# A change to a kernel

A Trainium2 kernel in raw Bass. Each change is traced through the code before it is run; then its result is given, and at the end why.

## The inputs

The reference program's inputs, by name, type and shape:

~~~text
L0_attn_x: float32 [2, 1024, 128]
L0_attn_W_attn: float32 [128, 384]
L0_attn_b_attn: float32 [384]
L0_attn_W_proj: float32 [128, 128]
L0_attn_b_proj: float32 [128]
L0_ffn_Wqkv: float32 [6, 128, 3072]
L0_ffn_q_scale: float32 [6, 64]
L0_ffn_k_scale: float32 [6, 64]
L0_ffn_Wo: float32 [6, 1024, 128]
L0_ffn_ln_g: float32 [6, 128]
L0_ffn_ln_b: float32 [6, 128]
L0_ffn_W1: float32 [6, 128, 682]
L0_ffn_b1: float32 [6, 682]
L0_ffn_W2: float32 [6, 341, 128]
L0_ffn_b2: float32 [6, 128]
~~~

## The kernel

This version passes the check below. Parts that the changes do not touch are left out, as marked.

~~~python
import concourse.bass as bass
from concourse import mybir
from contextlib import ExitStack
B, N, C, P = 2, 1024, 128, 128
TILES = B * N // P
PER_SEQ = N // P
DEPTH, HEADS, WIN = 6, 16, 32
D = 64
DA = C // HEADS
INNER = HEADS * D
FF = int(C * 4 * 2 / 3)
KEYS = WIN + P
FF_CHUNKS = [(0, 128), (128, 128), (256, FF - 256)]
CHUNKS = HEADS // 2
SUPER = 4
SUPERS = TILES // SUPER
HB = 8 * D
PAR = 9
EPS = 1e-5
class Stage:
    def __init__(self, first):
        self.first = first
        self.K = DA if first else D
        self.half = 8 * self.K
    def heads(self, c):
        if self.first:
            return 0, [(2 * c, 2 * c), (2 * c + 1, 2 * c + 1)]
        return 64 * (c % 2), [(g, 2 * g + c % 2) for g in (2 * (c // 2), 2 * (c // 2) + 1)]
    def column(self, head):
        return (head % 8) * self.K
def turn(t, c, opening):
    return t * 10 + (c - (0 if opening else 1) if c < 3 else c if c < 7 else 8)
def out_turn(t, half, closing):
    return t * 10 + (7 if half == 0 else 9 if closing else 12)
QK_AT, V_AT = [0, 1, 2, 4], [3, 5]
PROJECT = {0: 0, 1: 1, 3: 2, 4: 3, 5: 4, 7: 5}
SQUARE = {0: 0, 1: 1, 3: 2, 5: 3}
ROTARY = {1: 0, 2: 1, 4: 2, 6: 3}
VALUES = {4: 0, 7: 1}
LATE = (3, 7)
HEADS_T = {3: 0, 5: 1, 7: 2}
FIRST, LAYER = Stage(True), Stage(False)
def build(nc, x, Wa, ba, Wp, bp, Wqkv, Wo, scales, W1, W2, par, rope, ident, identb, mask, select, out):
    f32, bf16 = mybir.dt.float32, mybir.dt.bfloat16
    ALU, ACT, AX = mybir.AluOpType, mybir.ActivationFunctionType, mybir.AxisListType
    ctx = ExitStack()
    with ctx:
        def sb(name, shape, dt=f32):
            return ctx.enter_context(nc.sbuf_tensor(name, shape, dt))
        def sem(name):
            return ctx.enter_context(nc.semaphore(name))
        x_nat = sb("x_nat", [P, TILES, C])
        y_nat = sb("y_nat", [P, TILES, C])
        ln_nat = sb("ln_nat", [P, TILES, C])
        xA = sb("xA", [C, TILES + 1, P + 1])
        xB = sb("xB", [C, TILES + 1, P + 1])
        wa = sb("wa", [C, 3 * C])
        wp = sb("wp", [C // 2, 2, C])
        bias_a = sb("bias_a", [P, 3 * C])
        bias_p = sb("bias_p", [P, C])
        wqkv = sb("wqkv", [C, 3 * INNER])
        wo = sb("wo", [P, CHUNKS, C])
        w1 = sb("w1", [C, 2 * FF])
        w2 = sb("w2", [P, 3, C])
        vec = sb("vec", [P, PAR])
        scl = sb("scl", [P, 4, D])
        rope0 = sb("rope0", [P, 4, PER_SEQ, D])
        ropeL = sb("ropeL", [P, 4, TILES, D])
        idf = sb("idf", [P, P])
        idb = sb("idb", [P, P], mybir.dt.uint16)
        sel = sb("sel", [P, HEADS])
        shared = sb("shared", [P, 2 * HEADS * KEYS])
        kEach = shared[:, :].rearrange("p (a h k) -> p a h k", a=2, h=HEADS)
        msk = sb("msk", [P, TILES, KEYS], mybir.dt.uint16)
        follows = sb("follows", [P, TILES])
        half_neg = sb("half_neg", [P, TILES])
        xs = sb("xs", [C, 2, P])
        sq = sb("sq", [P, 2, HB])
        n2 = sb("n2", [P, 2, 8])
        n2c = sb("n2c", [P, 2, 8])
        rn = sb("rn", [P, 2, 8])
        tc_ = sb("tc_", [P, 2, HB])
        ts_ = sb("ts_", [P, 2, HB])
        tsum = sb("tsum", [P, 2, HB])
        w_nat = sb("w_nat", [P, 2, HB])
        qT = sb("qT", [P, 2, 8, P])
        kT = sb("kT", [P, 2, 8, KEYS])
        v = sb("v", [P, 2, INNER])
        vprev = sb("vprev", [WIN, 2, INNER])
        nmax = sb("nmax", [P, 2, HEADS])
        prob = sb("prob", [P, 2, 2, KEYS])
        lsum = sb("lsum", [P, 2, HEADS])
        linv = sb("linv", [P, 2, HEADS])
        pT = sb("pT", [P, 2, 2, P])
        pTprev = sb("pTprev", [WIN, 2, 2, WIN])
        o_nat = sb("o_nat", [P, 2, HB])
        oT = sb("oT", [P, 2, HB])
        xf = sb("xf", [C, 2, SUPER, P])
        xn = sb("xn", [P, SUPER, C])
        xnT = sb("xnT", [C, 2, SUPER * P])
        gl = sb("gl", [P, 2, SUPER * P])
        hid = shared[:, 0:2 * 3 * SUPER * P].rearrange("p (a i q) -> p a i q", a=2, i=3)
        stats = sb("stats", [P, TILES, 6])
        mv = sb("mv", [P, TILES, 2])
        veps = sb("veps", [P, TILES])
        rstd = sb("rstd", [P, TILES])
        bank = [ctx.enter_context(nc.psum_tensor(f"bank{i}", [P, 512], f32)) for i in range(8)]
        PJ, SB, PT, OB, TP, YB = bank[0:2], bank[2:4], bank[4], bank[5], bank[6], bank[7]
        phase = sem("phase")
        x_loaded, c_loaded = sem("x_loaded"), sem("c_loaded")
        scl_loaded, qkv_loaded, wo_loaded = sem("scl_loaded"), sem("qkv_loaded"), sem("wo_loaded")
        ffn_loaded = sem("ffn_loaded")
        edge = sem("edge")
        init_done = sem("init_done")
        rope_ready = sem("rope_ready")
        xs_ready = sem("xs_ready")
        pj_ready = sem("pj_ready")
        pj_act = sem("pj_act")
        pj_dve = sem("pj_dve")
        n2_ready = sem("n2_ready")
        pool_step = sem("pool_step")
        w_ready = sem("w_ready")
        tp_full, tp_free = sem("tp_full"), sem("tp_free")
        prev_ready = sem("prev_ready")
        s_ready = sem("s_ready")
        max_ready = sem("max_ready")
        p_ready = sem("p_ready")
        pt_full, pt_free = sem("pt_full"), sem("pt_free")
        pv_done = sem("pv_done")
        linv_ready = sem("linv_ready")
        o_evac = sem("o_evac")
        wo_done = sem("wo_done")
        y_free = sem("y_free")
        a_qkv = sem("a_qkv")
        k_each = sem("k_each")
        a_pj = sem("a_pj")
        ln_step, ln_pow = sem("ln_step"), sem("ln_pow")
        lnT_full, lnT_free = sem("lnT_full"), sem("lnT_free")
        f_x, f_t1, f_st, f_eps, f_pow, f_xn, f_t2, f_xnT = (sem(n) for n in (
            "f_x", "f_t1", "f_st", "f_eps", "f_pow", "f_xn", "f_t2", "f_xnT"))
        f_gate, f_act, f_up, f_hid, f_down, f_out = (sem(n) for n in (
            "f_gate", "f_act", "f_up", "f_hid", "f_down", "f_out"))
        out_ready, out_stored = sem("out_ready"), sem("out_stored")
        CONSTS = 16 * 9
        def at_least(eng, s, value):
            if not (isinstance(value, int) and value <= 0):
                eng.wait_ge(s, value)
        def begin(eng, k):
            at_least(eng, phase, 4 * k)
        def end(eng):
            eng.drain().then_inc(phase, 1)
        T1, T2, GATE, UP, DOWN = bank[0:2], bank[6], bank[2:4], bank[4:6], bank[7]
        def tiles(eng, tile, close, base):
            tile(base, 0, 0, True, False)
            tile(base + 1, 1, 1, False, False)
            with eng.Fori(1, TILES // 2 - 1) as i:
                tile(base + i * 2, i * 2, 0, False, False)
                tile(base + i * 2 + 1, i * 2 + 1, 1, False, False)
            tile(base + TILES - 2, TILES - 2, 0, False, False)
            tile(base + TILES - 1, TILES - 1, 1, False, True)
            close(base + TILES - 1, TILES - 1, 1)
        block = ctx.enter_context(nc.Block())
        @block.sync
        def _(eng):
            for s in range(SUPERS):
                eng.dma_start(x_nat[:, s * SUPER:(s + 1) * SUPER, :],
                              x[s * SUPER * P:(s + 1) * SUPER * P, :].rearrange("(t p) c -> p t c", p=P)
                              ).then_inc(x_loaded, 16)
            for dst, src in ((idf[:, :], ident), (idb[:, :], identb), (wa[:, :], Wa), (wp[:, :, :], Wp.rearrange("(h p) c -> p h c", h=2)),
                             (bias_a[:, :], ba), (bias_p[:, :], bp), (msk[:, :, :], mask),
                             (rope0[:, :, :, :], rope), (sel[:, :], select)):
                eng.dma_start(dst, src).then_inc(c_loaded, 16)
            for l in range(DEPTH):
                if l:
                    eng.wait_ge(rope_ready, 4 * l)
                eng.dma_start(scl[:, :, :], scales[l, :, :, :]).then_inc(scl_loaded, 16)
                if l:
                    eng.wait_ge(pj_ready, 6 * TILES * l)
                eng.dma_start(wqkv[:, :], Wqkv[l, :, :]).then_inc(qkv_loaded, 16)
                if l:
                    eng.wait_ge(wo_done, 2 * TILES * (l + 1))
                eng.dma_start(wo[:, :, :], Wo[l, :, :].rearrange("(i p) c -> p i c", p=P)).then_inc(wo_loaded, 16)
                if l:
                    eng.wait_ge(f_out, SUPERS * l)
                eng.dma_start(w1[:, :], W1[l, :, :]).then_inc(ffn_loaded, 16)
                eng.dma_start(w2[:, :, :], W2[l, :, :].rearrange("(i p) c -> p i c", p=P)).then_inc(ffn_loaded, 16)
                eng.dma_start(vec[:, :], par[l, :, :]).then_inc(ffn_loaded, 16)
            for s in range(SUPERS):
                eng.wait_ge(out_ready, s + 1)
                eng.dma_start(out[s * SUPER * P:(s + 1) * SUPER * P, :].rearrange("(t p) c -> p t c", p=P),
                              x_nat[:, s * SUPER:(s + 1) * SUPER, :]).then_inc(out_stored, 16)
            eng.wait_ge(out_stored, 16 * SUPERS)
        @block.gpsimd
        def _(eng):
            nc.gpsimd.memset(half_neg[:, :], -0.5).then_inc(init_done, 1)
            nc.gpsimd.memset(w_nat[:, :, :], 0.0).then_inc(init_done, 1)
            nc.gpsimd.memset(kT[:, :, :, :], 0.0).then_inc(init_done, 1)
            nc.gpsimd.memset(v[:, :, :], 0.0).then_inc(init_done, 1)
            nc.gpsimd.memset(xA[:, :, :], 0.0).then_inc(init_done, 1)
            nc.gpsimd.memset(xB[:, :, :], 0.0).then_inc(init_done, 1)
            nc.gpsimd.memset(o_nat[:, :, 0:P], 0.0).then_inc(init_done, 1)
            nc.gpsimd.memset(follows[:, :], 1.0).then_inc(init_done, 1)
            eng.wait_ge(init_done, 8)
            nc.gpsimd.memset(follows[:, 0:TILES:PER_SEQ], 0.0).then_inc(init_done, 1)
            eng.wait_ge(init_done, 9)
            def pow_rstd(k):
                eng.wait_ge(ln_step, 2 * k + 1)
                nc.gpsimd.tensor_tensor(rstd[:, :], veps[:, :], half_neg[:, :], ALU.pow).then_inc(ln_pow, 1)
            def rotate(q_idx):
                for j in range(4):
                    r, Q = j % 2, q_idx + j
                    eng.wait_ge(pj_dve, Q + 1)
                    nc.gpsimd.tensor_tensor(tsum[:, r, :], tc_[:, r, :], ts_[:, r, :], ALU.add)
                    nc.gpsimd.tensor_scalar(n2c[:, r, :], n2[:, r, :], 1e-24, None, ALU.max).then_inc(pool_step, 1)
                    eng.wait_ge(pool_step, 2 * Q + 1)
                    nc.gpsimd.tensor_tensor(rn[:, r, :], n2c[:, r, :], half_neg[:, 0:8], ALU.pow).then_inc(pool_step, 1)
                    eng.wait_ge(pool_step, 2 * Q + 2)
                    at_least(eng, tp_free, TILES + Q - 1)
                    nc.gpsimd.tensor_tensor(
                        w_nat[:, r, :].rearrange("p (h d) -> p h d", d=D), tsum[:, r, :].rearrange("p (h d) -> p h d", d=D),
                        rn[:, r, :].rearrange("p (h o) -> p h o", o=1).to_broadcast([P, 8, D]), ALU.mult).then_inc(w_ready, 1)
            pow_rstd(0)
            end(eng)
            begin(eng, 1)
            def split_keys(t, p):
                for c in range(CHUNKS):
                    if c == 0:
                        eng.wait_ge(tp_free, t + 1)
                        eng.wait_ge(prev_ready, t * 2 + 2)
                    nc.gpsimd.tensor_tensor(
                        kEach[:, p, 2 * c:2 * c + 2, :],
                        kT[:, p, 0, :].rearrange("p (o k) -> p o k", o=1).to_broadcast([P, 2, KEYS]),
                        sel[:, 2 * c:2 * c + 2].rearrange("p (h o) -> p h o", o=1).to_broadcast([P, 2, KEYS]),
                        ALU.mult).then_inc(k_each, 1)
            split_keys(0, 0)
            split_keys(1, 1)
            with eng.Fori(1, TILES // 2) as i:
                split_keys(i * 2, 0)
                split_keys(i * 2 + 1, 1)
            end(eng)
            begin(eng, 2)
            pow_rstd(1)
            pow_rstd(2)
            end(eng)
            begin(eng, 3)
            eng.wait_ge(c_loaded, CONSTS)
            with eng.Fori(0, DEPTH) as l:
                eng.wait_ge(scl_loaded, (l + 1) * 16)
                for k in range(4):
                    nc.gpsimd.tensor_tensor(
                        ropeL[:, k, :, :].rearrange("p (b t) d -> p b (t d)", b=B),
                        rope0[:, k, :, :].rearrange("p (o t) d -> p o (t d)", o=1).to_broadcast([P, B, PER_SEQ * D]),
                        ropeS(scl, k, P, B), ALU.mult).then_inc(rope_ready, 1)
                rotate(l * (TILES * 4))
                with eng.Fori(1, TILES) as n:
                    rotate((l * TILES + n) * 4)
                for s in range(SUPERS):
                    F = l * SUPERS + s
                    eng.wait_ge(f_eps, F + 1)
                    nc.gpsimd.tensor_tensor(rstd[:, 0:SUPER], veps[:, 0:SUPER], half_neg[:, 0:SUPER], ALU.pow
                                            ).then_inc(f_pow, 1)
            pow_rstd(3)
        @block.scalar
        def _(eng):
            def lnT(k):
                for s in range(SUPERS):
                    K = k * SUPERS + s
                    eng.wait_ge(lnT_full, K + 1)
                    src = bank[s][:, :].rearrange("p (t q) -> p t q", t=SUPER)
                    tl = slice(s * SUPER, (s + 1) * SUPER)
                    nc.scalar.activation(xA[:, tl, 1:P + 1], src, ACT.Copy)
                    for j in range(SUPER):
                        n = s * SUPER + j + 1
                        if n % PER_SEQ:
                            nc.scalar.activation(xA[:, n, 0:1], src[:, j, P - 1:P], ACT.Copy)
            def copy_input(n, p, shift):
                lo = C // 2
                nc.scalar.activation(xs[0:lo, p, :], xA[0:lo, n, 1:P + 1], ACT.Copy).then_inc(xs_ready, 1)
                a = 0 if shift else 1
                nc.scalar.activation(xs[lo:C, p, :], xA[lo:C, n, a:P + a], ACT.Copy).then_inc(xs_ready, 1)
            def shifted(l, s):
                lo, tl = C // 2, slice(s * SUPER, (s + 1) * SUPER)
                eng.wait_ge(y_free, (l + 1) * TILES + (s + 1) * SUPER)
                if s >= 2:
                    eng.wait_ge(edge, l + 1)
                    eng.wait_ge(f_t1, l * SUPERS + s - 1)
                nc.scalar.activation(xf[0:lo, s % 2, :, :], xB[0:lo, tl, 1:P + 1], ACT.Copy).then_inc(f_x, 1)
                nc.scalar.activation(xf[lo:C, s % 2, :, :], xB[lo:C, tl, 0:P], ACT.Copy).then_inc(f_x, 1)
            def exps(t, p, c, opening):
                st = stage[0]
                G, r = t * 8 + c, c % 2
                eng.wait_ge(max_ready, G + 1)
                at_least(eng, pt_full, (turn(t, c - 2, opening) if c >= 2 else turn(t - 1, c + 6, False)) + 1)
                for h, (g, head) in enumerate(st.heads(c)[1]):
                    last = nc.scalar.activation(
                        prob[:, r, h, :], SB[r][:, h * KEYS:(h + 1) * KEYS], ACT.Exp,
                        bias=nmax[:, p, 2 * c + h:2 * c + h + 1], accum_out=lsum[:, p, head:head + 1])
                last.then_inc(p_ready, 1)
            def square(t, j, fresh=False):
                J, Q = (t - TILES) * 6 + QK_AT[j], (t - TILES) * 4 + j
                eng.wait_ge(pj_ready, J + 1)
                if not (fresh and j < 2):
                    eng.wait_ge(n2_ready, Q - 1)
                nc.scalar.activation(sq[:, j % 2, :], PJ[QK_AT[j] % 2][:, :], ACT.Square).then_inc(pj_act, 1)
            def values(t, p, j):
                J = (t - TILES) * 6 + V_AT[j]
                eng.wait_ge(pj_ready, J + 1)
                eng.wait_ge(pv_done, (t - 1) * 8)
                eng.wait_ge(prev_ready, t * 2)
                nc.scalar.activation(v[:, p, j * HB:(j + 1) * HB], PJ[V_AT[j] % 2][:, :], ACT.Copy).then_inc(pj_act, 1)
            def heads_out_T(t, half, closing):
                eng.wait_ge(pt_full, out_turn(t, half, closing) + 1)
                at_least(eng, wo_done, (t - 1) * 2 + half + 1)
                rows, cols = (C // 2, P) if stage[0].first else (P, HB)
                nc.scalar.activation(oT[0:rows, half, 0:cols], PT[0:rows, 0:cols], ACT.Copy).then_inc(pt_free, 1)
            def heads_T(t, p, j):
                Q = TILES + (t - TILES) * 4 + j
                eng.wait_ge(tp_full, Q + 1)
                eng.wait_ge(s_ready, (t - 1) * 8)
                eng.wait_ge(prev_ready, t * 2)
                src = TP[:, :].rearrange("p (g q) -> p g q", g=4)
                g0 = 4 * (j // 2)
                dst = qT[:, p, g0:g0 + 4, :] if j % 2 == 0 else kT[:, p, g0:g0 + 4, WIN:KEYS]
                nc.scalar.activation(dst, src, ACT.Copy).then_inc(tp_free, 1)
            def heads_T_first(t, p):
                at_least(eng, s_ready, (t - 1) * 8)
                at_least(eng, prev_ready, t * 2)
                eng.wait_ge(tp_full, t + 1)
                nc.scalar.activation(qT[:, p, 0, :], TP[:, 0:P], ACT.Copy, scale=DA ** -0.5)
                nc.scalar.activation(kT[:, p, 0, WIN:KEYS], TP[:, P:2 * P], ACT.Copy).then_inc(tp_free, 1)
# ... lines 331 to 338 left out
            def tile_first(t, n, p, opening, closing):
                if not closing:
                    copy_input(n + 1, 1 - p, False)
                for c in range(CHUNKS):
                    if c < CHUNKS - 1:
                        exps(t, p, c + 1, opening)
                    elif not closing:
                        exps(t + 1, 1 - p, 0, False)
                    if c == 2 and not closing:
# ... lines 348 to 359 left out
            with eng.Fori(0, DEPTH) as l:
# ... lines 361 to 371 left out
                def tile(t, n, p, opening, closing):
                    if not closing:
                        copy_input(n + 1, 1 - p, True)
                    for c in range(CHUNKS):
                        if c < CHUNKS - 1:
                            exps(t, p, c + 1, opening)
                        elif not closing:
                            exps(t + 1, 1 - p, 0, False)
                        if c == 0 and opening:
# ... lines 381 to 394 left out
                def close(t, n, p):
                    shifted(l, 0)
                    shifted(l, 1)
                    heads_out_T(t, 1, True)
                tiles(eng, tile, close, t0)
                eng.wait_ge(ffn_loaded, (l + 1) * 48)
                def normed_T(s):
                    F = l * SUPERS + s
                    eng.wait_ge(f_t2, F + 1)
                    if s >= 2:
                        eng.wait_ge(f_up, (F - 1) * 3)
                    nc.scalar.activation(xnT[:, s % 2, :], T2[:, :], ACT.Identity, scale=vec[:, 0:1],
                                         bias=vec[:, 1:2]).then_inc(f_xnT, 1)
                def gate(s, i):
                    m = FF_CHUNKS[i][1]
                    k, r = (l * SUPERS + s) * 3 + i, (s * 3 + i) % 2
                    eng.wait_ge(f_gate, k + 1)
                    if s * 3 + i >= 2:
                        eng.wait_ge(f_hid, k - 1)
                    nc.scalar.activation(gl[0:m, r, :], GATE[r][0:m, :], ACT.Gelu,
                                         bias=vec[0:m, 5 + i:6 + i]).then_inc(f_act, 1)
# ... lines 416 to 426 left out
                eng.wait_ge(f_out, l * SUPERS + 2)
            for s in range(SUPERS):
                eng.wait_ge(lnT_full, 2 * SUPERS + s + 1)
                nc.scalar.activation(y_nat[:, s * SUPER:(s + 1) * SUPER, :],
                                     bank[s][:, :].rearrange("p (t q) -> p t q", t=SUPER), ACT.Copy
                                     ).then_inc(lnT_free, 1)
        @block.vector
        def _(eng):
            def norms(src, k, tl=range(TILES)):
                for n in tl:
                    last = nc.vector.bn_stats(stats[:, n, :], src[:, n, :])
                last.then_inc(f_st, 1)
                eng.wait_ge(f_st, fst[0])
                fst[0] += 1
                for n in tl:
                    last = nc.vector.bn_aggr(mv[:, n, :], stats[:, n, :])
                last.then_inc(f_st, 1)
                eng.wait_ge(f_st, fst[0])
                fst[0] += 1
                nc.vector.tensor_scalar(veps[:, :], mv[:, :, 1], EPS, None, ALU.add).then_inc(ln_step, 1)
                eng.wait_ge(ln_pow, k + 1)
                for n in tl:
                    last = nc.vector.tensor_scalar(ln_nat[:, n, :], src[:, n, :], mv[:, n, 0:1], rstd[:, n:n + 1],
                                                   ALU.subtract, ALU.mult)
                last.then_inc(ln_step, 1)
            fst = [1]
            def maxima(t, p, c):
                G, r = t * 8 + c, c % 2
                eng.wait_ge(s_ready, G + 1)
                if c == 0:
                    at_least(eng, p_ready, (t - 1) * 8)
                nc.vector.tensor_reduce(nmax[:, p, 2 * c:2 * c + 2],
                                        SB[r][:, 0:2 * KEYS].rearrange("p (h k) -> p h k", h=2),
                                        AX.X, ALU.max, negate=True).then_inc(max_ready, 1)
            def probs_T(t, c, opening):
                G, r = t * 8 + c, c % 2
                eng.wait_ge(pt_full, turn(t, c, opening) + 1)
                at_least(eng, pv_done, G - 1)
                nc.vector.tensor_copy(pT[:, r, :, :], PT[:, 0:2 * P].rearrange("p (h q) -> p h q", h=2))
                nc.vector.tensor_copy(pTprev[:, r, :, :],
                                      PT[0:WIN, 2 * P:2 * P + 2 * WIN].rearrange("p (h q) -> p h q", h=2)
                                      ).then_inc(pt_free, 1)
            def heads_out(t, p, half):
                H, w = t * 2 + half, stage[0].K
                eng.wait_ge(pv_done, t * 8 + 4 * half + 4)
                hs = slice(8 * half, 8 * half + 8)
                nc.vector.reciprocal(linv[:, p, hs], lsum[:, p, hs]).then_inc(linv_ready, 1)
                eng.wait_ge(linv_ready, H + 1)
                nc.vector.tensor_tensor(
                    o_nat[:, half, 0:w * 8].rearrange("p (h d) -> p h d", d=w),
                    OB[:, 0:w * 8].rearrange("p (h d) -> p h d", d=w),
                    linv[:, p, hs].rearrange("p (h o) -> p h o", o=1).to_broadcast([P, 8, w]),
                    ALU.mult).then_inc(o_evac, 1)
            def residual(t, n):
                eng.wait_ge(wo_done, t * 2 + 2)
                if stage[0].first:
                    nc.vector.tensor_tensor(y_nat[:, n, :], YB[:, 0:C], bias_p[:, :], ALU.add).then_inc(y_free, 1)
                else:
                    nc.vector.tensor_tensor(xB[:, n + 1, 0:1], YB[:, P - 1:P], xA[:, n, P:P + 1], ALU.add)
                    nc.vector.tensor_tensor(xB[:, n, 1:P + 1], YB[:, 0:P], xA[:, n, 1:P + 1], ALU.add
                                            ).then_inc(y_free, 1)
            def copy_prev(t, n, p):
                at_least(eng, s_ready, (t - 1) * 8)
                at_least(eng, pv_done, (t - 1) * 8)
                nc.vector.tensor_scalar(kT[:, p, :, 0:WIN], kT[:, 1 - p, :, P:KEYS], follows[:, bass.ds(n, 1)], None, ALU.mult).then_inc(prev_ready, 1)
                nc.vector.tensor_copy(vprev[:, p, :], v[P - WIN:P, 1 - p, :]).then_inc(prev_ready, 1)
            def rotary(t, n, j, fresh=False):
                i = t - TILES
                Q, r, pj = i * 4 + j, j % 2, PJ[QK_AT[j] % 2]
                eng.wait_ge(pj_act, i * 6 + QK_AT[j] + 1)
                if not (fresh and j < 2):
                    eng.wait_ge(w_ready, Q - 1)
                heads3 = "p (h d) -> p h d"
                nc.vector.tensor_reduce(n2[:, r, :], sq[:, r, :].rearrange(heads3, d=D), AX.X, ALU.add
                                        ).then_inc(n2_ready, 1)
                k = 2 * (j % 2)
                nc.vector.tensor_tensor(
                    tc_[:, r, :].rearrange(heads3, d=D), pj[:, :].rearrange(heads3, d=D),
                    ropeL[:, k, n, :].rearrange("p (o d) -> p o d", o=1).to_broadcast([P, 8, D]), ALU.mult)
                for a in range(2):
                    lo, hi = a * (D // 2), (1 - a) * (D // 2)
                    last = nc.vector.tensor_tensor(
                        ts_[:, r, :].rearrange(heads3, d=D)[:, :, lo:lo + D // 2],
                        pj[:, :].rearrange(heads3, d=D)[:, :, hi:hi + D // 2],
                        ropeL[:, k + 1, n, lo:lo + D // 2].rearrange("p (o d) -> p o d", o=1
                                                                     ).to_broadcast([P, 8, D // 2]), ALU.mult)
                last.then_inc(pj_dve, 1)
            def qkv_first(t, p):
                eng.wait_ge(a_pj, t + 1)
                at_least(eng, tp_free, t)
                at_least(eng, pv_done, (t - 1) * 8)
                at_least(eng, prev_ready, t * 2)
                nc.vector.tensor_tensor(w_nat[:, 0, 0:2 * C], PJ[0][:, 0:2 * C], bias_a[:, 0:2 * C], ALU.add
                                        ).then_inc(a_qkv, 1)
                nc.vector.tensor_tensor(v[:, p, 0:C], PJ[0][:, 2 * C:3 * C], bias_a[:, 2 * C:3 * C], ALU.add
                                        ).then_inc(a_qkv, 1)
            stage = [FIRST]
            eng.wait_ge(x_loaded, 16 * SUPERS)
            norms(x_nat, 0)
            end(eng)
            begin(eng, 1)
            eng.wait_ge(c_loaded, CONSTS)
            copy_prev(0, 0, 0)
            qkv_first(0, 0)
            maxima(0, 0, 0)
            maxima(0, 0, 1)
            def tile_first(t, n, p, opening, closing):
                for c in range(CHUNKS):
                    if c == 1 and not opening:
                        heads_out(t - 1, 1 - p, 1)
                    if c == 5:
                        heads_out(t, p, 0)
                    if c not in LATE:
                        probs_T(t, c, opening)
                    if c < CHUNKS - 2:
                        maxima(t, p, c + 2)
                    elif not closing:
                        maxima(t + 1, 1 - p, c + 2 - CHUNKS)
                    if c in LATE:
                        probs_T(t, c, opening)
                    if c == 1 and not closing:
                        qkv_first(t + 1, 1 - p)
                    if c == 3 and not closing:
                        eng.wait_ge(tp_free, t + 1)
                        eng.wait_ge(a_qkv, t * 2 + 2)
                        copy_prev(t + 1, n + 1, 1 - p)
                    if c == 4 and not opening:
                        residual(t - 1, n - 1)
            def close(t, n, p):
                heads_out(t, p, 1)
                residual(t, n)
            tiles(eng, tile_first, close, 0)
            end(eng)
            begin(eng, 2)
            norms(y_nat, 1)
            eng.wait_ge(ln_step, 4)
            for n in range(TILES):
                last = nc.vector.tensor_tensor(x_nat[:, n, :], x_nat[:, n, :], ln_nat[:, n, :], ALU.add)
            last.then_inc(f_st, 1)
            eng.wait_ge(f_st, fst[0])
            fst[0] += 1
            norms(x_nat, 2)
            end(eng)
            stage[0] = LAYER
            base_st = fst[0] - 1
            begin(eng, 3)
            with eng.Fori(0, DEPTH) as l:
                t0 = TILES + l * TILES
                eng.wait_ge(rope_ready, l * 4 + 4)
                rotary(t0, 0, 0, True)
                rotary(t0, 0, 1, True)
                copy_prev(t0, 0, 0)
                rotary(t0, 0, 2, True)
                maxima(t0, 0, 0)
                maxima(t0, 0, 1)
                rotary(t0, 0, 3, True)
                def tile(t, n, p, opening, closing):
                    for c in range(CHUNKS):
                        if c == 1 and not opening:
# ... lines 586 to 590 left out
                        if c < CHUNKS - 2:
                            maxima(t, p, c + 2)
                        elif not closing:
                            maxima(t + 1, 1 - p, c + 2 - CHUNKS)
                        if c in LATE:
# ... lines 596 to 604 left out
                def norm_stats(s):
                    F = l * SUPERS + s
                    eng.wait_ge(f_t1, F + 1)
                    for j in range(SUPER):
                        last = nc.vector.bn_stats(stats[:, j, :], T1[s % 2][:, j * C:(j + 1) * C])
                    eng.drain()
                    for j in range(SUPER):
                        last = nc.vector.bn_aggr(mv[:, j, :], stats[:, j, :])
                    last.then_inc(f_st, 1)
                    eng.wait_ge(f_st, F + 1 + base_st)
                    nc.vector.tensor_scalar(veps[:, 0:SUPER], mv[:, 0:SUPER, 1], EPS, None, ALU.add).then_inc(f_eps, 1)
                def norm(s):
                    F = l * SUPERS + s
                    eng.wait_ge(f_pow, F + 1)
                    if s:
                        eng.wait_ge(f_t2, F)
                    for j in range(SUPER):
                        last = nc.vector.tensor_scalar(xn[:, j, :], T1[s % 2][:, j * C:(j + 1) * C], mv[:, j, 0:1],
                                                       rstd[:, j:j + 1], ALU.subtract, ALU.mult)
                    last.then_inc(f_xn, 1)
                def hidden(s, i):
                    m = FF_CHUNKS[i][1]
                    k, r = (l * SUPERS + s) * 3 + i, (s * 3 + i) % 2
                    eng.wait_ge(f_act, k + 1)
                    eng.wait_ge(f_up, k + 1)
                    nc.vector.scalar_tensor_tensor(hid[0:m, s % 2, i, :], UP[r][0:m, :], vec[0:m, 2 + i:3 + i],
                                                   gl[0:m, r, :], ALU.add, ALU.mult).then_inc(f_hid, 1)
                def output(s):
                    eng.wait_ge(f_down, l * SUPERS + s + 1)
                    y4 = DOWN[:, :].rearrange("p (t q) -> p t q", t=SUPER)
                    t4 = slice(s * SUPER, (s + 1) * SUPER)
                    nc.vector.scalar_tensor_tensor(xA[:, s * SUPER + 1:(s + 1) * SUPER + 1, 0:1], y4[:, :, P - 1:P],
                                                   vec[:, 8:9], xB[:, t4, P:P + 1], ALU.add, ALU.add)
                    nc.vector.scalar_tensor_tensor(xA[:, t4, 1:P + 1], y4, vec[:, 8:9], xB[:, t4, 1:P + 1],
                                                   ALU.add, ALU.add).then_inc(f_out, 1)
                def close(t, n, p):
                    eng.wait_ge(y_free, t0 + PER_SEQ)
                    nc.vector.memset(xB[:, PER_SEQ, 0:1], 0.0).then_inc(edge, 1)
                    norm_stats(0)
                    heads_out(t, p, 1)
                    norm(0)
                    norm_stats(1)
                    residual(t, n)
# ... lines 648 to 673 left out
            eng.wait_ge(f_st, at + 2)
            nc.vector.tensor_scalar(veps[:, :], mv[:, :, 1], EPS, None, ALU.add).then_inc(ln_step, 1)
            eng.wait_ge(ln_pow, 4)
            for n in range(TILES):
# ... lines 678 to 681 left out
            for s in range(SUPERS):
                t4 = slice(s * SUPER, (s + 1) * SUPER)
                nc.vector.tensor_tensor(x_nat[:, t4, :], x_nat[:, t4, :], ln_nat[:, t4, :], ALU.add).then_inc(out_ready, 1)
        @block.tensor
        def _(eng):
            def transposes(src, k):
                for s in range(SUPERS):
                    for j in range(SUPER):
                        last = nc.tensor.transpose(bank[s][:, j * P:(j + 1) * P], src(s * SUPER + j), idf[:, :])
                    last.then_inc(lnT_full, 1)
            def scores(t, n, p, c):
                st = stage[0]
                G, r = t * 8 + c, c % 2
                base, pair = st.heads(c)
                if c == 0:
                    eng.wait_ge(tp_free, t + 1 if st.first else TILES + (t - TILES) * 4 + 2)
                    eng.wait_ge(prev_ready, t * 2 + 2)
                if st.first:
                    eng.wait_ge(k_each, t * CHUNKS + c + 1)
                if c == 4 and not st.first:
                    eng.wait_ge(tp_free, TILES + (t - TILES) * 4 + 4)
                at_least(eng, p_ready, G - 1)
                nc.tensor.matmul(SB[r][:, 0:2 * KEYS], idb[:, :].bitcast(bf16),
                                 msk[:, n, :].bitcast(bf16).rearrange("p (o k) -> p o k", o=1).to_broadcast([P, 2, KEYS]),
                                 start=True, stop=False, skip_group_check=True)
                for h, (g, head) in enumerate(pair):
                    lhs, rhs = ((qT[:, p, 0, :], kEach[:, p, g, :]) if st.first else
                                (qT[base:base + D, p, g, :], kT[base:base + D, p, g, :]))
                    last = nc.tensor.matmul(SB[r][:, h * KEYS:(h + 1) * KEYS], lhs, rhs, start=False, stop=True,
                                            skip_group_check=True)
                last.then_inc(s_ready, 1)
            def transpose_probs(t, c, opening):
                G, r = t * 8 + c, c % 2
                eng.wait_ge(p_ready, G + 1)
                at_least(eng, pt_free, turn(t, c, opening))
                for h in range(2):
                    nc.tensor.transpose(PT[:, h * P:(h + 1) * P], prob[:, r, h, WIN:KEYS], idf[:, :])
                for h in range(2):
                    last = nc.tensor.transpose(PT[0:WIN, 2 * P + h * WIN:2 * P + (h + 1) * WIN],
                                               prob[0:WIN, r, h, 0:WIN], idf[0:WIN, 0:WIN])
                last.then_inc(pt_full, 1)
            def weigh_values(t, p, c, opening):
                st = stage[0]
                eng.wait_ge(pt_free, turn(t, c, opening) + 1)
                if c == 0:
                    at_least(eng, o_evac, t * 2)
                    if st.first:
                        eng.wait_ge(a_qkv, t * 2 + 2)
                    else:
                        eng.wait_ge(pj_act, (t - TILES) * 6 + V_AT[0] + 1)
                if c == 4:
                    eng.wait_ge(o_evac, t * 2 + 1)
                    if not st.first:
                        eng.wait_ge(pj_act, (t - TILES) * 6 + V_AT[1] + 1)
                r = c % 2
                for h, (g, head) in enumerate(st.heads(c)[1]):
                    a, vc = st.column(head), slice(head * st.K, (head + 1) * st.K)
                    nc.tensor.matmul(OB[:, a:a + st.K], pT[:, r, h, :], v[:, p, vc], start=True, stop=False,
                                     skip_group_check=True)
                    last = nc.tensor.matmul(OB[0:WIN, a:a + st.K], pTprev[:, r, h, :], vprev[:, p, vc],
                                            start=False, stop=True, skip_group_check=True)
                last.then_inc(pv_done, 1)
            def project(t, p, x, fresh=False):
                i = t - TILES
                if x == 0:
                    eng.wait_ge(xs_ready, t * 2 + 2)
                if not (fresh and x < 2):
                    eng.wait_ge(pj_act, i * 6 + x - 1)
                    if x in (0, 2, 3, 4):
                        eng.wait_ge(pj_dve, i * 4 + {0: 0, 2: 1, 3: 2, 4: 3}[x])
                col = [0, INNER, HB, 2 * INNER, INNER + HB, 2 * INNER + HB][x]
                nc.tensor.matmul(PJ[x % 2][:, :], xs[:, p, :], wqkv[:, col:col + HB], start=True, stop=True
                                 ).then_inc(pj_ready, 1)
            def transpose_heads(t, j):
                Q = (t - TILES) * 4 + j
                eng.wait_ge(w_ready, Q + 1)
                eng.wait_ge(tp_free, TILES + Q)
                for i in range(4):
                    last = nc.tensor.transpose(TP[:, i * P:(i + 1) * P], w_nat[:, j % 2, i * P:(i + 1) * P], idf[:, :])
                last.then_inc(tp_full, 1)
            def project_first(t, p):
                eng.wait_ge(xs_ready, t * 2 + 2)
                at_least(eng, a_qkv, t * 2)
                nc.tensor.matmul(PJ[0][:, 0:3 * C], xs[:, p, :], wa[:, :], start=True, stop=True).then_inc(a_pj, 1)
            def transpose_first(t):
                eng.wait_ge(a_qkv, t * 2 + 1)
                at_least(eng, tp_free, t)
                for i in range(2):
                    last = nc.tensor.transpose(TP[:, i * P:(i + 1) * P], w_nat[:, 0, i * P:(i + 1) * P], idf[:, :])
                last.then_inc(tp_full, 1)
            def transpose_out(t, half, closing):
                eng.wait_ge(o_evac, t * 2 + half + 1)
                eng.wait_ge(pt_free, out_turn(t, half, closing))
                for i in range(1 if stage[0].first else 4):
                    last = nc.tensor.transpose(PT[:, i * P:(i + 1) * P], o_nat[:, half, i * P:(i + 1) * P], idf[:, :])
                last.then_inc(pt_full, 1)
            def project_out(t, half, closing):
                eng.wait_ge(pt_free, out_turn(t, half, closing) + 1)
                if half == 0:
                    at_least(eng, y_free, t)
                if stage[0].first:
                    nc.tensor.matmul(YB[:, 0:C], oT[0:C // 2, half, 0:P], wp[:, half, :], start=half == 0,
                                     stop=half == 1).then_inc(wo_done, 1)
                    return
                for i in range(4):
                    last = nc.tensor.matmul(YB[:, 0:P], wo[:, 4 * half + i, :], oT[:, half, i * P:(i + 1) * P],
                                            start=half == 0 and i == 0, stop=half == 1 and i == 3)
                last.then_inc(wo_done, 1)
            def tile(t, n, p, opening, closing):
                for c in range(CHUNKS):
                    if c not in LATE:
                        transpose_probs(t, c, opening)
                    if c < CHUNKS - 2:
                        scores(t, n, p, c + 2)
                    elif not closing:
                        scores(t + 1, n + 1, 1 - p, c + 2 - CHUNKS)
                    if stage[0].first:
                        if not closing:
                            if c == 0:
                                project_first(t + 1, 1 - p)
                            if c == 2:
                                transpose_first(t + 1)
                    else:
                        if not closing and c in PROJECT:
                            project(t + 1, 1 - p, PROJECT[c])
                    if c:
                        weigh_values(t, p, c - 1, opening)
                    elif not opening:
                        weigh_values(t - 1, 1 - p, CHUNKS - 1, False)
                    if c in LATE:
                        transpose_probs(t, c, opening)
                    if not stage[0].first:
                        if c == 0 and opening:
                            transpose_heads(t, 2)
                        if c == 1:
                            transpose_heads(t, 3)
                        if not closing and c in HEADS_T:
                            transpose_heads(t + 1, HEADS_T[c])
                    if not opening:
                        if c == 2:
                            transpose_out(t - 1, 1, False)
                        if c == 3:
                            project_out(t - 1, 1, False)
                    if c == 6:
                        transpose_out(t, 0, False)
                    if c == 7:
                        project_out(t, 0, False)
            def close(t, n, p):
                weigh_values(t, p, CHUNKS - 1, False)
                transpose_out(t, 1, True)
                project_out(t, 1, True)
            stage = [FIRST]
            eng.wait_ge(c_loaded, CONSTS)
            eng.wait_ge(ln_step, 2)
            transposes(lambda n: ln_nat[:, n, :], 0)
            end(eng)
            begin(eng, 1)
            project_first(0, 0)
            transpose_first(0)
            scores(0, 0, 0, 0)
            scores(0, 0, 0, 1)
            tiles(eng, tile, close, 0)
            end(eng)
            begin(eng, 2)
            eng.wait_ge(ln_step, 6)
            transposes(lambda n: ln_nat[:, n, :], 1)
            end(eng)
            stage[0] = LAYER
            begin(eng, 3)
            with eng.Fori(0, DEPTH) as l:
                eng.wait_ge(qkv_loaded, (l + 1) * 16)
                eng.wait_ge(wo_loaded, (l + 1) * 16)
                t0 = TILES + l * TILES
                project(t0, 0, 0, True)
                project(t0, 0, 1, True)
                project(t0, 0, 2, True)
                project(t0, 0, 3, True)
                transpose_heads(t0, 0)
                transpose_heads(t0, 1)
                scores(t0, 0, 0, 0)
                scores(t0, 0, 0, 1)
                project(t0, 0, 4, True)
                project(t0, 0, 5, True)
                def transpose_in(s):
                    F = l * SUPERS + s
                    eng.wait_ge(f_x, F * 2 + 2)
                    for j in range(SUPER):
                        last = nc.tensor.transpose(T1[s % 2][:, j * C:(j + 1) * C], xf[:, s % 2, j, :], idf[:, :])
                    last.then_inc(f_t1, 1)
                def transpose_normed(s):
                    eng.wait_ge(f_xn, l * SUPERS + s + 1)
                    for j in range(SUPER):
                        last = nc.tensor.transpose(T2[:, j * P:(j + 1) * P], xn[:, j, :], idf[:, :])
                    last.then_inc(f_t2, 1)
                def gate_up(s, i):
                    a, m = FF_CHUNKS[i]
                    F, r = l * SUPERS + s, (s * 3 + i) % 2
                    if i == 0:
                        eng.wait_ge(f_xnT, F + 1)
                    if s * 3 + i >= 2:
                        eng.wait_ge(f_hid, F * 3 + i - 1)
                    nc.tensor.matmul(GATE[r][0:m, :], w1[:, FF + a:FF + a + m], xnT[:, s % 2, :], start=True, stop=True
                                     ).then_inc(f_gate, 1)
                    nc.tensor.matmul(UP[r][0:m, :], w1[:, a:a + m], xnT[:, s % 2, :], start=True, stop=True
                                     ).then_inc(f_up, 1)
                def down(s):
                    F = l * SUPERS + s
                    eng.wait_ge(f_hid, F * 3 + 3)
                    if s:
                        eng.wait_ge(f_out, F)
                    else:
                        eng.wait_ge(y_free, t0 + TILES)
                    for i, (_, m) in enumerate(FF_CHUNKS):
                        last = nc.tensor.matmul(DOWN[:, :], w2[0:m, i, :], hid[0:m, s % 2, i, :], start=i == 0, stop=i == 2)
                    last.then_inc(f_down, 1)
                def close_layer(t, n, p):
                    transpose_in(0)
                    weigh_values(t, p, CHUNKS - 1, False)
                    transpose_in(1)
                    transpose_out(t, 1, True)
                    transpose_normed(0)
                    project_out(t, 1, True)
# ... lines 904 to 918 left out
def ropeS(scl, k, P, B):
    return scl[:, k, :].rearrange("p (o d) -> p o d", o=1).to_broadcast([P, B * 8, 64])
def _constants():
# ... lines 922 to 925 left out
    t = np.arange(N, dtype=f)
    freqs = t[:, None] * inv_freq[None, :]
    freqs = np.concatenate([freqs, freqs], -1)
    base = (half + f(0.4 * D)) / f(1.4 * D)
    scale = base[None, :] ** ((t - f(N // 2)) / f(WIN // 2))[:, None]
    scale = np.concatenate([scale, scale], -1).astype(f)
    cos, sin = np.cos(freqs), np.sin(freqs)
# ... lines 933 to 935 left out
    rope = tabs.reshape(4, PER_SEQ, P, D).transpose(2, 0, 1, 3).astype(f)
    i = np.arange(P)[:, None]
    j = np.arange(KEYS)[None, :] - WIN
    ok = (j <= i) & (j >= i - WIN)
    tile = np.arange(TILES)[:, None, None] % PER_SEQ
    ok = ok[None] & ((j[None] >= 0) | (tile > 0))
    mask = np.where(ok, 0.0, -1e30).transpose(1, 0, 2).astype(f)
    eye = np.eye(P, dtype=f)
    def bf16_bits(a):
        return (np.ascontiguousarray(a).view(np.uint32) >> 16).astype(np.uint16)
    return np.ascontiguousarray(rope), eye, bf16_bits(eye), bf16_bits(mask)
def kernel(L0_attn_x, L0_attn_W_attn, L0_attn_b_attn, L0_attn_W_proj, L0_attn_b_proj, L0_ffn_Wqkv, L0_ffn_q_scale,
# ... lines 948 to 951 left out
    A = np.ascontiguousarray
    rope, eye, eyeb, mask = _constants()
    def swap(s):
        return np.concatenate([s[:, D // 2:], s[:, :D // 2]], -1)
    qs, ks = np.asarray(L0_ffn_q_scale), np.asarray(L0_ffn_k_scale)
    scales = np.stack([qs, swap(qs), ks, swap(ks)], 1)
    scales = A(np.broadcast_to(scales[:, None], (DEPTH, P, 4, D)))
    par = np.zeros((DEPTH, P, PAR), np.float32)
    b1 = np.asarray(L0_ffn_b1)
# ... lines 961 to 974 left out
    aps = [nc.dram_tensor(k, a.shape, mybir.dt.from_np(a.dtype), kind="ExternalInput").ap() for k, a in ins.items()]
    out = nc.dram_tensor("out", (B * N, C), mybir.dt.float32, kind="ExternalOutput").ap()
# ... lines 977 to 980 left out
~~~

## The check

Each version is built for the chip and then run in the instruction-level simulator with its race detector on. The run must end, and the outputs must be finite and agree with the reference within bounds. A version can fail by a data race, a semaphore race, a deadlock, NaN or inf, wrong values, a read of memory that it has not written, or a refusal by the build. The simulator fills memory that was never written with NaN and refuses most reads of bytes that still belong to an earlier tile. The race detector takes semaphore waits and drains, with what follows from them, as order. Queue order serves between TensorE's matmuls and transposes, except in the row-tile case below; on another engine it does not order a compute instruction's write after an earlier compute instruction's read, whatever the distance. It also counts as data races, when nothing orders them, two engines on one PSUM bank and 32-partition quadrant, reads included; two matmuls from different row tiles of one tiling mode into one bank and quadrant; and two Pool instructions in which different Q7 cores both read or both write the same 16 partitions, the cores being counted from each operand's start partition. A wait on an engine's compute instruction covers its earlier compute instructions. Most reads of SBUF or PSUM bytes last written under another tensor's name are refused, padding included.

## Change 1, to the kernel above

~~~diff
--- before.py
+++ after.py
@@ -118,6 +118,7 @@
         pj_act = sem("pj_act")
         pj_dve = sem("pj_dve")
         n2_ready = sem("n2_ready")
+        n2c_ready = sem("n2c_ready")
         pool_step = sem("pool_step")
         w_ready = sem("w_ready")
         tp_full, tp_free = sem("tp_full"), sem("tp_free")
@@ -209,11 +210,10 @@
             def rotate(q_idx):
                 for j in range(4):
                     r, Q = j % 2, q_idx + j
+                    eng.wait_ge(n2c_ready, Q + 1)
+                    nc.gpsimd.tensor_tensor(rn[:, r, :], n2c[:, r, :], half_neg[:, 0:8], ALU.pow).then_inc(pool_step, 1)
                     eng.wait_ge(pj_dve, Q + 1)
-                    nc.gpsimd.tensor_tensor(tsum[:, r, :], tc_[:, r, :], ts_[:, r, :], ALU.add)
-                    nc.gpsimd.tensor_scalar(n2c[:, r, :], n2[:, r, :], 1e-24, None, ALU.max).then_inc(pool_step, 1)
-                    eng.wait_ge(pool_step, 2 * Q + 1)
-                    nc.gpsimd.tensor_tensor(rn[:, r, :], n2c[:, r, :], half_neg[:, 0:8], ALU.pow).then_inc(pool_step, 1)
+                    nc.gpsimd.tensor_tensor(tsum[:, r, :], tc_[:, r, :], ts_[:, r, :], ALU.add).then_inc(pool_step, 1)
                     eng.wait_ge(pool_step, 2 * Q + 2)
                     at_least(eng, tp_free, TILES + Q - 1)
                     nc.gpsimd.tensor_tensor(
@@ -503,6 +503,8 @@
                 nc.vector.tensor_tensor(
                     tc_[:, r, :].rearrange(heads3, d=D), pj[:, :].rearrange(heads3, d=D),
                     ropeL[:, k, n, :].rearrange("p (o d) -> p o d", o=1).to_broadcast([P, 8, D]), ALU.mult)
+                eng.wait_ge(n2_ready, Q + 1)
+                nc.vector.tensor_scalar(n2c[:, r, :], n2[:, r, :], 1e-24, None, ALU.max).then_inc(n2c_ready, 1)
                 for a in range(2):
                     lo, hi = a * (D // 2), (1 - a) * (D // 2)
                     last = nc.vector.tensor_tensor(
@@ -791,6 +793,8 @@
                 for c in range(CHUNKS):
                     if c not in LATE:
                         transpose_probs(t, c, opening)
+                    if c in (2, 6):
+                        weigh_values(t, p, c - 1, opening)
                     if c < CHUNKS - 2:
                         scores(t, n, p, c + 2)
                     elif not closing:
@@ -804,7 +808,9 @@
                     else:
                         if not closing and c in PROJECT:
                             project(t + 1, 1 - p, PROJECT[c])
-                    if c:
+                    if c in (2, 6):
+                        pass
+                    elif c:
                         weigh_values(t, p, c - 1, opening)
                     elif not opening:
                         weigh_values(t - 1, 1 - p, CHUNKS - 1, False)
~~~

### Trace

1. The diff, in order.
   - New semaphore `n2c_ready`.
   - Pool `rotate`: the clamp into `n2c` is gone. The pow into `rn` comes first, behind `n2c_ready >= Q+1`. The add into `tsum` comes second, behind `pj_dve >= Q+1`, and now increments `pool_step`. The wait on `2*Q+1` is gone.
   - Vector `rotary`: after the `tc_` product, `wait_ge(n2_ready, Q + 1)` and the clamp `n2[r]` -> `n2c[r]`, incrementing `n2c_ready`.
   - TensorE `tile`, both stages: for c = 2 and 6, `weigh_values(t, p, c - 1)` moves ahead of `scores(c + 2)`. It touches OB (bank 5), `pT[1]`, `pTprev[1]`, `v`, `vprev` and `pv_done`.
   - The old call position becomes `pass` for c in (2, 6).

2. Semaphore count and legality. The printed list is below the 256 semaphores on the core, of which some are reserved. The clamp is a Vector `tensor_scalar` over [128, 8] fp32, SBUF to SBUF, with immediate 1e-24, a normal fp32 number. Every operand starts at partition 0, so no quadrant mismatch arises. On Pool the operands also all start at partition 0, so each Q7 core keeps its own partitions.

3. `n2c_ready` counting. One increment per rotary call, Q = i*4 + j. Opening of layer 0: Q = 0, 1, 2, 3 give values 1 to 4, and `rotate(0)` waits for 1 to 4. Layer 1, tile 0: Pool passes q_idx = 64 and Vector has i = 16, so Q = 64 on both sides. Last trip: Q = 6*64 - 1 = 383, wait 384. The counts match as long as Vector runs the rotary calls in Q order, which the existing `pj_dve` wait also needs. The tile lines that make the later calls are partly left out.

4. Does the clamp read `n2[r]` before the reduce has landed? The Trainium skill warns that a Vector read after write on one engine can be stale without a semaphore. The reduce increments `n2_ready` to Q+1, and the clamp waits for exactly that. The reduce is ahead of it on the same queue, so this cannot block.

5. Can reduce Q overwrite `n2[r]` while clamp Q-2 still reads it? The reader has moved onto Vector, where queue order gives no cover. For non-fresh calls the reduce follows `wait_ge(w_ready, Q - 1)`, i.e. mult Q-2 done. That mult follows pow Q-2 (`pool_step`), which waited for `n2c_ready >= Q-1`, the clamp of Q-2. For Q = 10 the chain is `w_ready` 9, mult 8, pow 8, clamp 8. The chain closes it in the steady state.

6. The fresh calls with j < 2 skip that wait. At layer 1, Q = 64, the last user of slot 0 is Q = 62. Vector first executes `eng.wait_ge(rope_ready, l * 4 + 4)`, value 8. Those increments come from Pool products issued after all of layer 0's `rotate` calls, and a wait on one covers earlier Pool instructions, mult 62 included. Pow 62 and clamp 62 follow from it. Q = 65 is covered likewise through 63. In layer 0, Q = 0 and 1 have no predecessor.

7. Clamp Q writes `n2c[r]`, last read by pow Q-2 on Pool. The same `w_ready` or `rope_ready` fact orders that read before the write. The only bytes of `n2c` that Pool reads are written first by the clamp, under the same name, so no NaN can be read.

8. The removed wait `pool_step >= 2*Q+1` also kept pow Q from overwriting `rn[r]` under mult Q-2, since it covered earlier Pool work. What does that now? Pow Q waits for `n2c_ready >= Q+1`. Clamp Q runs after Vector saw `w_ready >= Q-1`, which is mult Q-2 complete. Example: pow 5 needs clamp 5, which needs `w_ready` 4, mult 3. At fresh calls with j < 2 the `rope_ready` wait supplies it. Mult Q-1 uses the other slot of `rn`.

9. `tsum` and the mult. The add writes `tsum[r]` after `pj_dve >= Q+1`, whose Vector instruction sits behind the same `w_ready` wait, so mult Q-2 has finished reading. `pool_step` still gains two per Q: pow 2Q+1, add 2Q+2. The mult waits for 2Q+2, which only both together can reach, so `rn[r]` and `tsum[r]` are ready. At Q = 0 it waits for 2, at Q = 383 for 768. No other printed line waits on `pool_step`, and both increments are from Pool in queue order. `pj_dve` is placed on the last `ts_` product and so also covers `tc_`. The next `tc_` and `ts_` writes stand behind `w_ready`, or behind `rope_ready` at fresh calls with j < 2, thus behind the add.

10. Could Pool now block where it did not? Pow waits for a clamp issued before the `ts_` products of the same rotary call. Vector needs nothing from Pool between them. No cycle results. The mult's `tp_free` condition is unchanged.

11. TensorE move: does the early `weigh_values` wait on something that needs `scores(c+2)`? Its wait is `pt_free >= turn(t, c-1) + 1`. At c = 2, `transpose_probs(t, 2)` just before waits for `pt_free >= turn(t, 2)`. Opening at t = 0: turn(1)+1 = 2 and turn(2) = 2. Middle t = 5: turn(1)+1 = 51, turn(2) = 51. At c = 6, t = 5: turn(5)+1 = 56, turn(6) = 56. The wait is already met each time, including the last tile. The extra waits in `weigh_values` belong to chunks 0 and 4 only, not 1 and 5. No deadlock comes from the move.

12. Operands of the moved matmuls. Chunk 1 uses the first half of `v`, chunk 5 the second. For a layer, chunk 0 waited on `V_AT[0]` and chunk 4 on `V_AT[1]`, both earlier on the queue; the first stage waited on `a_qkv`. `vprev[p]` is covered by the `prev_ready >= t*2+2` wait of `scores(t, 0)`, long issued. `pT[1]` and `pTprev[1]` are the copies behind `pt_free`.

13. PSUM. The order of matmuls into OB among themselves is unchanged, so each head's start and accumulate pair keeps its written bits. `scores(c+2)` goes to SB[0], bank 2, and its p_ready wait travels with it. OB readers are held by `o_evac`, checked at chunks 0 and 4. The OB matmuls start at row 0, while the base-64 score matmuls go to SB[1], so no row-tile conflict is created.

14. Did anyone use `pv_done` as proof that a score had finished? Values t*8+2 and t*8+6 come earlier now. `probs_T(3)` and `probs_T(7)` wait on those, and need only the old `pT[1]` readers, weigh 1 and weigh 5. `maxima` waits on `s_ready` itself. Other waits use t*8+4 or multiples of 8, whose instructions still follow the same scores. Waits on `s_ready` only gain coverage.

15. Values. Clamp, power and products are the same fp32 arithmetic, and max on Vector gives the same result. The left-out tile lines are untouched.

16. Weighing: no fault was found. The riskiest new access is pow Q writing `rn[r]` after mult Q-2 read it, with the Pool wait removed. It is closed by `eng.wait_ge(w_ready, Q - 1)` in `rotary`, and by `eng.wait_ge(rope_ready, l * 4 + 4)` at a layer's opening. The forecast is a pass.

Verdict before the run: it passes the check (chance of passing: 93 in 100).

### Result

The version passed the check.

## Why change 1 passed

A near version failed with a data race:

~~~text
RaceCondition: Single-core race (core 0)
READ(tsum) without proper synchronization with prior op WRITE(tsum) which is Pool instruction #153, but this READ is only synchronized with Pool instructions through #152.
Prior Instruction I-244 :  PL TensorTensor wait:S[pj_dve]>=R[Pool_tmp_233] out=[dt.float32@tsum_set:[[1024, 128], [1, 512]]] in=[dt.float32@tc__set:[[1024, 128], [1, 512]], dt.float32@ts__set:[[1024, 128], [1, 512]]] op=AluOpType.add 
[cut]
~~~

From that version to this one:

~~~diff
--- before.py
+++ after.py
@@ -119,4 +119,5 @@
         pj_dve = sem("pj_dve")
         n2_ready = sem("n2_ready")
+        n2c_ready = sem("n2c_ready")
         pool_step = sem("pool_step")
         w_ready = sem("w_ready")
@@ -210,10 +211,8 @@
                 for j in range(4):
                     r, Q = j % 2, q_idx + j
-                    eng.wait_ge(n2_ready, Q + 1)
-                    nc.gpsimd.tensor_scalar(n2c[:, r, :], n2[:, r, :], 1e-24, None, ALU.max).then_inc(pool_step, 1)
-                    eng.wait_ge(pool_step, 2 * Q + 1)
+                    eng.wait_ge(n2c_ready, Q + 1)
                     nc.gpsimd.tensor_tensor(rn[:, r, :], n2c[:, r, :], half_neg[:, 0:8], ALU.pow).then_inc(pool_step, 1)
                     eng.wait_ge(pj_dve, Q + 1)
-                    nc.gpsimd.tensor_tensor(tsum[:, r, :], tc_[:, r, :], ts_[:, r, :], ALU.add)
+                    nc.gpsimd.tensor_tensor(tsum[:, r, :], tc_[:, r, :], ts_[:, r, :], ALU.add).then_inc(pool_step, 1)
                     eng.wait_ge(pool_step, 2 * Q + 2)
                     at_least(eng, tp_free, TILES + Q - 1)
@@ -505,4 +504,6 @@
                     tc_[:, r, :].rearrange(heads3, d=D), pj[:, :].rearrange(heads3, d=D),
                     ropeL[:, k, n, :].rearrange("p (o d) -> p o d", o=1).to_broadcast([P, 8, D]), ALU.mult)
+                eng.wait_ge(n2_ready, Q + 1)
+                nc.vector.tensor_scalar(n2c[:, r, :], n2[:, r, :], 1e-24, None, ALU.max).then_inc(n2c_ready, 1)
                 for a in range(2):
                     lo, hi = a * (D // 2), (1 - a) * (D // 2)
~~~

The easiest place to break is the product into `w_nat`, which reads both `rn` and `tsum`. Its wait is `eng.wait_ge(pool_step, 2 * Q + 2)`. It holds because the two increments per Q now sit on the pow (2Q+1) and on the add into `tsum` (2Q+2), so the value cannot be reached before the add has completed.

In the near version the increments sat on the clamp and the pow, and the add came after both with none. The pow alone then brought `pool_step` to 2Q+2. The message names the add as the prior write, Pool instruction #153, with the read synchronized only through #152. #152 is likely the pow and the cut reader likely the product into `w_nat`. The deciding rule comes from the check and the message: a wait on an engine's compute instruction covers it and its earlier compute instructions, not a later one.

Moving the clamp to Vector is held by `eng.wait_ge(n2_ready, Q + 1)` before it. Reuse of `n2`, `n2c`, `rn` and `tsum` is held by `eng.wait_ge(w_ready, Q - 1)`, and at a layer's first two calls by `eng.wait_ge(rope_ready, l * 4 + 4)`. The moved `weigh_values` finds its `pt_free` value already met: 51 against 51 at t = 5, c = 2. The chip was not run.

The trace in hindsight. The forecast was right. Step 9 decided it: both increments are needed for 2Q+2, so the product sees `rn` and `tsum`; steps 5, 6 and 8 close the reuse.

Step 9 is false in "sits behind the same `w_ready` wait": fresh calls with j < 2 skip it, and `rope_ready` covers them, as step 6 shows.

Step 14 is false in "Other waits use t*8+4 or multiples of 8": `at_least(eng, pv_done, G - 1)` also gives t*8-1, t*8+1, t*8+3 and t*8+5. Those values come from `weigh_values` calls that did not move, so the outcome stands.

Step 3 assumed rotary calls in Q order on partly left-out lines; the pass is consistent with that.

To carry over. When instructions sharing one counting semaphore are reordered or moved to another engine, check that the last producer a consumer reads, or a later compute instruction of that producer's engine, carries an increment that the consumer's wait value needs, and re-derive the slot-reuse order the removed wait gave.
